# A change to a kernel

A Trainium2 kernel in Tile. Each change is traced through the code before it is run; then its result is given, and at the end why.

## The inputs

From the reference program:

~~~python
kernel_name = 'mk_prb_d1_jaxref_r4_e641d0'
_drawn_inputs = setup_inputs
def setup_inputs(seed: int=0):
    np.random.seed(seed)
    _w = jnp.asarray
    def _L0_attn_setup():
        import jax, jax.numpy as jnp
        import numpy as np
        B, S, H, NH = (1, 1024, 256, 16)
        DH = H // NH
        def _split_heads(x):
            b, s, h = x.shape
            return jnp.transpose(x.reshape(b, s, NH, DH), (0, 2, 1, 3))
        key = jax.random.key(seed)
        ks = jax.random.split(key, 9)
        sc = 0.02
        return {'queries': jax.random.normal(ks[0], (B, S, H), jnp.float32), 'keys': jax.random.normal(ks[1], (B, S, H), jnp.float32), 'values': jax.random.normal(ks[2], (B, S, H), jnp.float32), 'Wq_w': jax.random.normal(ks[3], (H, H), jnp.float32) * sc, 'Wq_b': jax.random.normal(ks[4], (H,), jnp.float32) * sc, 'Wk_w': jax.random.normal(ks[5], (H, H), jnp.float32) * sc, 'Wk_b': jax.random.normal(ks[6], (H,), jnp.float32) * sc, 'Wv_w': jax.random.normal(ks[7], (H, H), jnp.float32) * sc, 'Wv_b': jax.random.normal(ks[8], (H,), jnp.float32) * sc}
    _L0_attn_in = _L0_attn_setup()
    def _L0_ffn_setup():
        import jax, jax.numpy as jnp
        import numpy as np
        MAX_VAL = 100.0
        key = jax.random.key(seed)
        k1, k2, k3 = jax.random.split(key, 3)
        B, S, D_IN, D_OUT = (4, 2048, 256, 256)
        x = jax.random.normal(k1, (B, S, D_IN), dtype=jnp.float32)
        weights = jax.random.normal(k2, (D_OUT, D_IN), dtype=jnp.float32)
        scale = jnp.ones((D_OUT,), dtype=jnp.float32)
        bias = jax.random.normal(k3, (D_OUT,), dtype=jnp.float32)
        return {'x': x, 'weights': weights, 'scale': scale, 'bias': bias}
    _L0_ffn_in = _L0_ffn_setup()
    _d = {'L0_attn_queries': _L0_attn_in['queries'], 'L0_attn_keys': _L0_attn_in['keys'], 'L0_attn_values': _L0_attn_in['values'], 'L0_attn_Wq_w': _L0_attn_in['Wq_w'], 'L0_attn_Wq_b': _L0_attn_in['Wq_b'], 'L0_attn_Wk_w': _L0_attn_in['Wk_w'], 'L0_attn_Wk_b': _L0_attn_in['Wk_b'], 'L0_attn_Wv_w': _L0_attn_in['Wv_w'], 'L0_attn_Wv_b': _L0_attn_in['Wv_b'], 'L0_ffn_weights': _L0_ffn_in['weights'], 'L0_ffn_scale': _L0_ffn_in['scale'], 'L0_ffn_bias': _L0_ffn_in['bias']}
    _x0 = _d['L0_attn_queries']
    _d['L0_attn_queries'] = jax.random.normal(jax.random.fold_in(jax.random.key(seed), 1), (16, 1024, 256), dtype=_x0.dtype)
    del _x0
    return _d
def setup_inputs(seed=0):
    import zlib
    import numpy as np
    out = dict(_drawn_inputs(seed))
    spreads = {'L0_ffn_scale': (1.0, 0.2)}
    factors = {'L0_attn_keys': 8.0,
     'L0_attn_values': 8.0,
     'L0_attn_Wq_w': 8.0,
     'L0_attn_Wq_b': 8.0,
     'L0_attn_Wk_w': 8.0,
     'L0_attn_Wk_b': 55.889,
     'L0_attn_Wv_w': 8.0,
     'L0_attn_Wv_b': 64.0}
    for name, (base, spread) in spreads.items():
        noise = np.random.default_rng([zlib.crc32(name.encode()), seed]).standard_normal(out[name].shape)
        drawn = base * np.exp(spread * noise) if base else spread * noise
        out[name] = jnp.asarray(drawn.astype(out[name].dtype))
    for name, factor in factors.items():
        out[name] = (out[name] * factor).astype(out[name].dtype)
    return out
~~~

## The kernel

This version passes the check below. Lines that stand in the diff are not repeated here, as marked.

~~~python
from contextlib import ExitStack
import concourse.bass as bass
import concourse.tile as tile
from concourse import mybir
from concourse.masks import make_identity
from concourse._compat import with_exitstack
F32 = mybir.dt.float32
F32R = mybir.dt.float32r
AF = mybir.ActivationFunctionType
ALU = mybir.AluOpType
AX = mybir.AxisListType
# ... lines 12 to 19 stand in the diff
        self._tc, self._engine = tc, engine
    def __getattr__(self, name):
        method = getattr(self._engine, name)
        def call(*args, **kwargs):
            return self._tc.keep_in_program_order(method(*args, **kwargs))
        return call
@with_exitstack
def kernel_body(
    ctx: ExitStack,
    tc: tile.TileContext,
    x_in: bass.AP,
    keysT: bass.AP,
    valuesT: bass.AP,
    wqT: bass.AP,
    bq: bass.AP,
    wkT: bass.AP,
    bk: bass.AP,
    wvT: bass.AP,
    bv: bass.AP,
    wfT: bass.AP,
    fscale: bass.AP,
    fbias: bass.AP,
    out: bass.AP,
    NB: int,
):
    nc = tc.nc
    S = 1024
    H = 256
    NH = 16
    DH = 16
    HALF = 512
    NTT = S // P
    NG = NH // 4
    NHG = NB * NG * 2
    NSTEP = NHG * NTT
    RMAX = 3 * DH
    RALL = RMAX + 2
    cp = ctx.enter_context(tc.tile_pool(name="cp", bufs=1))
    ld = ctx.enter_context(tc.tile_pool(name="ld", bufs=2))
    wk = ctx.enter_context(tc.tile_pool(name="wk", bufs=2))
    pr_ = ctx.enter_context(tc.tile_pool(name="probs", bufs=10))
    dr = ctx.enter_context(tc.tile_pool(name="dr", bufs=2, space=DRAM))
    ps = ctx.enter_context(tc.tile_pool(name="ps", bufs=3, space=PSUM))
    psm = ctx.enter_context(tc.tile_pool(name="psm", bufs=2, space=PSUM))
    psa = ctx.enter_context(tc.tile_pool(name="psa", bufs=1, space=PSUM))
    pe = InOrder(tc, nc.tensor)
    ve = InOrder(tc, nc.vector)
    ac = InOrder(tc, nc.scalar)
    sy = InOrder(tc, nc.sync)
# ... lines 69 to 79 stand in the diff
        queue.dma_start(
# ... lines 81 to 207 stand in the diff
            jj = hb * 2 + j2
            n = 0
# ... lines 210 to 221 stand in the diff
            acc,
            fsc.unsqueeze(1).to_broadcast([P, 2, H]),
            ALU.mult,
        )
    def residual(b, e, xn, y):
        xt = x_tiles[b, e]
        po.tensor_tensor(y, y, fbi.unsqueeze(1).to_broadcast([P, 4, H]), ALU.add)
        po.tensor_scalar(y, y, -100.0, 100.0, ALU.max, ALU.min)
# ... lines 230 to 256 stand in the diff
    def run_due(step):
        for k in sorted(agenda):
            if k <= step:
                for fn, args in agenda.pop(k):
# ... lines 261 to 279 stand in the diff
            bx["y"] = wk.tile([P, 4, H], F32, name="y", bufs=1)
# ... lines 281 to 318 stand in the diff
        b, g = divmod(bg, NG)
        pr, jj = divmod(t, 4)
        if t == 0 and part == 0:
            mts[hg] = wk.tile([P, 2, 2, 4, 2], F32, name="mt")
        t_q = QB[b, g]
        mp = psm.tile([P, 2, HALF], F32, name="mp")
        for par in range(2):
# ... lines 326 to 337 stand in the diff
        m1 = wk.tile([P, 16], F32, name="m1")
        ve.tensor_reduce(m1, mt.rearrange("p a c j t -> p (a c j) t"), AX.X, ALU.max)
        return m1
    def c_path(hg, m1):
        bg, e = divmod(hg, 2)
        b, g = divmod(bg, NG)
        tp = ps.tile([16, P], F32, name="ps")
        pe.transpose(tp, m1, ident)
        ch = wk.tile([16, 2, P], F32R, name="ch")
        ac.mul(ch[:, 0], tp, -1.0)
# ... lines 348 to 363 stand in the diff
        bg, e = divmod(hg, 2)
        b, g = divmod(bg, NG)
        pr, par = divmod(j, 2)
# ... lines 367 to 374 stand in the diff
        pt = pr_.tile([P, HALF], F32, name="pt")
        ac.activation(pt, sp, AF.Exp, scale=0.25)
        probs[n, j] = pt
# ... lines 378 to 384 stand in the diff
                    probs.pop((n, j)),
                    start=(t == 0),
                    stop=(t == NTT - 1),
                    tile_position=(0, j * 32),
                )
    avs = {}
    numer = {}
    rzb = {}
    def av_evac(hg):
        bg, e = divmod(hg, 2)
        if e == 0:
            avs[bg] = wk.tile([P, S], F32, name="avs")
        ac.copy(
            avs[bg][:, e * HALF : (e + 1) * HALF].rearrange("q (p jj) -> q jj p", jj=4),
            avp.rearrange("q (jj p) -> q jj p", jj=4),
        )
    def norm_gather(bg):
        b, g = divmod(bg, NG)
        m, gp = divmod(g, 2)
        a = avs.pop(bg)
        if gp == 0:
            numer[b, m] = wk.tile([P, S], F32, name="numer", bufs=1)
            rzb[b, m] = wk.tile([P, S], F32, name="rzb", bufs=1)
        nt = numer[b, m]
        z = wk.tile([P, 32], F32, name="z")
        for j in range(4):
            sy.dma_start(
                z[j * 32 : (j + 1) * 32],
# ... lines 413 to 421 stand in the diff
        ve.reciprocal(rz, zs.pop(bg))
        rd = dr.tile([4, S], F32, name="rd")
        sy.dma_start(rd.rearrange("j (q s) -> (j q) s", s=32), rz)
        rds[bg] = rd
    def norm_bcast(bg):
        b, g = divmod(bg, NG)
# ... lines 428 to 544 stand in the diff
            return
        m_unit(k, part)
        if part == 1:
            if k % NTT == NTT - 1:
# ... lines 549 to 555 stand in the diff
    def a_next(n):
        if not 0 <= n < NSTEP:
            return
        av_unit(n)
# ... lines 560 to 581 stand in the diff
                c_next()
            elif c == "D":
                run_due(dd.pop(0))
    run_due(NSTEP + 100)
    assert not agenda
_INS = [
    "L0_attn_queries",
    "L0_attn_keys",
    "L0_attn_values",
    "L0_attn_Wq_w",
    "L0_attn_Wq_b",
    "L0_attn_Wk_w",
    "L0_attn_Wk_b",
    "L0_attn_Wv_w",
    "L0_attn_Wv_b",
    "L0_ffn_weights",
    "L0_ffn_scale",
    "L0_ffn_bias",
]
_TRANSPOSED = {
    "L0_attn_keys",
    "L0_attn_values",
    "L0_attn_Wq_w",
    "L0_attn_Wk_w",
# ... lines 606 to 611 stand in the diff
        args.append(
            nc.dram_tensor(name, a.shape, mybir.dt.from_np(a.dtype), kind="ExternalInput").ap()
        )
    args.append(
        nc.dram_tensor("out_0_dram", (nb, 1024, 256), F32, kind="ExternalOutput").ap()
    )
    with tile.TileContext(nc) as tc:
        kernel_body(tc, *args, nb)
def kernel(**inputs):
    import numpy as np
    import concourse.bacc as bacc
    from concourse.bass_utils import run_bass_kernel_spmd
    nc = bacc.Bacc("TRN2", target_bir_lowering=False, num_devices=1)
    arrays = {}
    for name in _INS:
# ... lines 627 to 632 stand in the diff
    return r.results[0]["out_0_dram"]
~~~

## The check

Each version is built for the chip and then run in the instruction-level simulator with its race detector on. The run must end, and the outputs must be finite and agree with the reference within bounds. A version can fail by a data race, a semaphore race, a deadlock, NaN or inf, wrong values, a read of memory that it has not written, or a refusal by the build. The simulator fills memory that was never written with NaN and refuses most reads of bytes that still belong to an earlier tile. Tile gives a tile its slot at its first write; tiles of one tag take their slots in the order in which the code first writes them, while other ready work may be reordered; a deadlock over slots is found when the kernel is built.

## Change 1, to the kernel above

~~~diff
--- before.py
+++ after.py
@@ -12,8 +12,10 @@
 PSUM = bass.MemoryType.PSUM
 DRAM = bass.MemoryType.DRAM
 P = 128
-LEAD = 12
-PATTERN = "DSASMSMSDCSASMSMS"
+LEAD = 10
+EXTRA = 4
+PATTERN = "DSMSMSSADCSMSMSSA"
+RAMP = "DSMSMSSADCSMSMSSMA"
 AV_LAG = 1
 class InOrder:
     def __init__(self, tc, engine):
@@ -69,11 +71,20 @@
     po = InOrder(tc, nc.gpsimd)
     ident = cp.tile([P, P], F32, name="ident")
     make_identity(nc, ident)
+    pick_z = cp.tile([P, 4 * DH], F32, name="pick_z")
+    pick_n = cp.tile([P, 4 * DH], F32, name="pick_n")
+    def make_picks():
+        cols = ident.rearrange("k (j r) -> k j r", r=32)
+        for t, src in (
+            (pick_z, cols[:, :, DH : DH + 1].to_broadcast([P, 4, DH])),
+            (pick_n, cols[:, :, 0:DH]),
+        ):
+            po.tensor_copy(t.rearrange("k (j d) -> k j d", d=DH), src)
     nhalf = cp.tile([P, 4], F32, name="nhalf")
     po.memset(nhalf, -0.5)
     def column(src, name):
         t = cp.tile([P, 2], F32, name=name)
-        ac.dma_start(t, src.rearrange("(m p) -> p m", p=P))
+        sy.dma_start(t, src.rearrange("(m p) -> p m", p=P))
         return t
     def load_x(b, e, queue):
         t = ld.tile([P, 4, H], F32, name="xres", bufs=4)
@@ -81,127 +92,179 @@
             t, x_in[b, e * HALF : (e + 1) * HALF, :].rearrange("(p jj) c -> p jj c", jj=4)
         )
         return t
-    def fetch_w(src, queue, name, bufs):
-        raw = wk.tile([P, 2, H], F32, name=name, bufs=bufs)
-        queue.dma_start(raw, src.rearrange("(k p) o -> p k o", p=P))
-        return raw
-    def split_w(raw, parts):
-        ve.tensor_copy(parts[0], raw)
-        ve.tensor_tensor(parts[1], raw, parts[0].bitcast(F32), ALU.subtract)
-        return parts
-    def fetch_T(src, e, queue, raw):
+    def fetch_w(src, raw):
+        sy.dma_start(raw, src.rearrange("(k p) o -> p k o", p=P))
+    def fetch_T(src, e, raw):
+        sy.dma_start(
+            raw, src.rearrange("(k p) s -> p k s", p=P)[:, :, e * HALF : (e + 1) * HALF]
+        )
+    def split(raw, hi, lo, hi_eng, lo_eng):
         for k in range(2):
-            queue.dma_start(raw[k], src[k * P : (k + 1) * P, e * HALF : (e + 1) * HALF])
-    def split_T(raw, hi, lo, lo_eng):
-        for k in range(2):
-            ac.copy(hi[k], raw[k])
-            lo_eng.tensor_tensor(lo[k], raw[k], hi[k].bitcast(F32), ALU.subtract)
+            (hi_eng.copy if hi_eng is ac else hi_eng.tensor_copy)(hi[k], raw[:, k])
+            lo_eng.tensor_tensor(lo[k], raw[:, k], hi[k].bitcast(F32), ALU.subtract)
         return hi, lo
     def halves(t):
         return [t[:, 0], t[:, 1]]
     def spare():
         t = pr_.tile([P, HALF], F32R, name="pt")
         return t
-    def spare_w():
-        return [spare().rearrange("p (k o) -> p k o", k=2) for _ in range(2)]
     PRODS = ((0, 0), (0, 1), (1, 0))
-    def proj_T(w, xT, bias, m, dst, fast):
+    def proj_T(w, xT, bias, m, dst, engs):
         acc = ps.tile([P, HALF], F32, name="ps")
         n = 0
         for a, c in PRODS:
             for k in range(2):
                 pe.matmul(
-                        acc,
-                        w[a][:, k, m * P : (m + 1) * P],
-                        xT[c][k],
-                        start=(n == 0),
-                        stop=(n == 5),
-                    )
+                    acc,
+                    w[a][k][:, m * P : (m + 1) * P],
+                    xT[c][k],
+                    start=(n == 0),
+                    stop=(n == 5),
+                )
                 n += 1
+        hi_eng, lo_eng = engs
         q32 = wk.tile([P, HALF], F32, name="q32")
         ac.activation(q32, acc, AF.Relu, bias=bias[:, m : m + 1])
-        if fast:
+        if hi_eng is ac:
             ac.activation(dst[:, 0], acc, AF.Relu, bias=bias[:, m : m + 1])
-            ve.tensor_tensor(dst[:, 1], q32, dst[:, 0].bitcast(F32), ALU.subtract)
+        elif hi_eng is ve:
+            ve.tensor_scalar(dst[:, 0], acc, bias[:, m : m + 1], 0.0, ALU.add, ALU.max)
         else:
-            po.tensor_copy(dst[:, 0], q32)
-            po.tensor_tensor(dst[:, 1], q32, dst[:, 0].bitcast(F32), ALU.subtract)
+            hi_eng.tensor_copy(dst[:, 0], q32)
+        lo_eng.tensor_tensor(dst[:, 1], q32, dst[:, 0].bitcast(F32), ALU.subtract)
     SEG_Q = (0, 1, 0)
     SEG_K = (0, 0, 1)
-    KB = cp.tile([P, NH // 2, 2, S], F32R, name="KB")
+    KB = cp.tile([P, 2, 2, 2, 2, 2, HALF], F32R, name="KB")
     V = cp.tile([P, NTT, NH, DH + 1], F32, name="V")
     avp = psa.tile([P, HALF], F32, name="avp")
-    QBS = [cp.tile([P, 2, S], F32R, name=f"QB{i}") for i in range(3)]
-    k_hl = dr.tile([2, H, S], F32, name="k_hl", bufs=1)
+    QBS = [cp.tile([P, 2, 2, HALF], F32R, name=f"QB{i}") for i in range(3)]
+    k_hl = dr.tile([2, 2, H, HALF], F32, name="k_hl", bufs=1)
     x_tiles = {}
-    def k_proj(e, m, fast=False):
-        kk = wk.tile([P, 2, HALF], F32R, name="qsp")
-        proj_T(WkT, kT[e], bkc, m, kk, fast)
+    def k_proj(e, m, engs=(po, po), stored=(0, 1)):
+        kk = wk.tile([P, 2, HALF], F32R, name="qsp", bufs=3)
+        proj_T(WkT, kT[e], bkc, m, kk, engs)
+        for h in stored:
+            hl_store(k_hl[:, e], kk, m, h)
+        return kk
+    def hl_store(dst, src, m, h):
+        r0 = m * P + h * 64
         sy.dma_start(
-            k_hl[:, m * P : (m + 1) * P, e * HALF : (e + 1) * HALF].rearrange("l p s -> p l s"),
-            kk.bitcast(F32),
-        )
-    def kb_load(m):
+            dst[:, r0 : r0 + 64].rearrange("l p s -> p l s"),
+            src[h * 64 : (h + 1) * 64].bitcast(F32),
+        )
+    def expand(dst, src, g, halves_, seg_of):
         for par in range(2):
+            r0 = g * 64 + par * 32
             for seg in range(3):
+                r = par * 64 + seg * DH
                 sy.dma_start(
-                    KB[
-                        par * 64 + seg * DH : par * 64 + (seg + 1) * DH,
-                        m * 4 : m * 4 + 4,
-                        par,
-                    ].bitcast(F32),
-                    k_hl[SEG_K[seg], m * P : (m + 1) * P].rearrange(
-                        "(hp par d) s -> par d hp s", par=2, d=DH
-                    )[par],
+                    dst(r, par).bitcast(F32),
+                    src[seg_of[seg], halves_, r0 : r0 + 32].rearrange(
+                        "e (d pr) s -> d e (pr s)", pr=2
+                    ),
                 )
-    def zero_rows(m):
-        for hp in range(m * 4, m * 4 + 4):
+    def kb_load(g, e0=0, e1=2):
+        def dst(r, par):
+            return KB[r : r + DH, par, g // 2, e0:e1, g % 2].rearrange(
+                "d e pr s -> d e (pr s)"
+            )
+        expand(dst, k_hl, g, slice(e0, e1), SEG_K)
+    def zero_rows(g):
+        for e in range(2):
             for par in range(2):
-                po.memset(KB[64 - par * 64 : 128 - par * 64, hp, par].bitcast(F32), 0.0)
-    def fill_pads():
-        ones = wk.tile([DH, S], F32, name="avs")
-        zeros = wk.tile([DH, S], F32, name="y", bufs=1)
-        po.memset(ones, 1.0)
-        po.memset(zeros, 0.0)
+                po.memset(
+                    KB[64 - par * 64 : 128 - par * 64, par, g // 2, e, g % 2].bitcast(F32), 0.0
+                )
+    def sel_tile(seg_of):
+        t = pr_.tile([P, 2, 2, P], F32R, name="pt")
+        ve.memset(t.bitcast(F32), 0.0)
+        cols = ident[:, 0:64].rearrange("k (par d pr) -> k par d pr", par=2, pr=2)
+        for pr in range(2):
+            for seg in range(3):
+                ve.tensor_copy(
+                    t[:, pr, seg_of[seg]].rearrange("k (par r) -> k par r", par=2)[
+                        :, :, seg * DH : (seg + 1) * DH
+                    ],
+                    cols[:, :, :, pr],
+                )
+        return t
+    def spread(sel, pr, hl):
+        acc = ps.tile([P, HALF], F32, name="ps")
+        for part in range(2):
+            pe.matmul(acc, sel[:, pr, part], hl[:, part], start=(part == 0), stop=(part == 1))
+        return acc
+    def k_spread(e, kk):
+        for pr in range(2):
+            acc = spread(sel_k, pr, kk)
+            ac.copy(KB[0:RMAX, 0, 0, e, 0, pr], acc[0:RMAX])
+            ve.tensor_copy(KB[64 : 64 + RMAX, 1, 0, e, 0, pr], acc[64 : 64 + RMAX])
+    def q_spread(qsp):
+        QB[0, 0] = QBS[0]
+        for pr in range(2):
+            acc = spread(sel_q, pr, qsp)
+            if pr == 0:
+                ac.copy(QBS[0][:, 0, pr], acc)
+            else:
+                ve.tensor_copy(QBS[0][:, 0, pr], acc)
+    def pad_tile(value):
+        t = pr_.tile([DH, HALF], F32, name="pt")
+        po.memset(t, value)
+        return t
+    def pad_keys(ones):
         for par in range(2):
-            r = par * 64 + RMAX
             sy.dma_start(
-                KB[r : r + DH, :, par].bitcast(F32),
-                ones.unsqueeze(1).to_broadcast([DH, NH // 2, S]),
+                KB[par * 64 + RMAX : (par + 1) * 64, par]
+                .rearrange("r m e g pr s -> r (m e g pr) s")
+                .bitcast(F32),
+                ones.unsqueeze(1).to_broadcast([DH, 16, HALF]),
             )
-            for qb in QBS:
-                sy.dma_start(
-                    qb[r : r + DH].bitcast(F32), zeros.unsqueeze(1).to_broadcast([DH, 2, S])
-                )
-    def ln_stats(b, e):
-        xt = x_tiles[b, e]
-        st = wk.tile([P, 4, 6], F32, name="bnst")
+    def pad_queries(i, zeros=None):
+        if zeros is None:
+            zeros = wk.tile([DH, HALF], F32, name="avs")
+            po.memset(zeros, 0.0)
+        for par in range(2):
+            sy.dma_start(
+                QBS[i][par * 64 + RMAX : (par + 1) * 64]
+                .rearrange("r e pr s -> r (e pr) s")
+                .bitcast(F32),
+                zeros.unsqueeze(1).to_broadcast([DH, 4, HALF]),
+            )
+    def ln_stats(b, e, jj):
+        bx = boxes.setdefault((b, e), {})
+        if jj == 0:
+            bx["st"] = wk.tile([P, 4, 6], F32, name="bnst")
+        ve.bn_stats(bx["st"][:, jj], x_tiles[b, e][:, jj])
+    def ln_scale(b, e):
+        bx = boxes[b, e]
         mv = wk.tile([P, 4, 2], F32, name="bnmv")
         for jj in range(4):
-            ve.bn_stats(st[:, jj], xt[:, jj])
-        for jj in range(4):
-            ve.bn_aggr(mv[:, jj], st[:, jj])
+            ve.bn_aggr(mv[:, jj], bx["st"][:, jj])
         vpe = wk.tile([P, 4], F32, name="vpe")
         po.tensor_scalar(vpe, mv[:, :, 1], 1e-5, None, ALU.add)
         rs = wk.tile([P, 4], F32, name="rs")
         po.tensor_tensor(rs, vpe, nhalf, ALU.pow)
-        return mv, rs
-    def ln_apply(b, e, mv, rs, fast):
+        bx["ln"] = mv, rs
+    def ln_apply(b, e, mv, rs, eng):
         xt = x_tiles[b, e]
         xn = wk.tile([P, 4, H], F32, name="xn")
         for jj in range(4):
-            (ve if fast else po).tensor_scalar(
+            eng.tensor_scalar(
                 xn[:, jj], xt[:, jj], mv[:, jj, 0:1], rs[:, jj : jj + 1], ALU.subtract, ALU.mult
             )
         return xn
-    def transposed(xn, xT, k):
+    def transposed(xn, xT, k, hi_eng, lo_eng):
         tp = ps.tile([P, HALF], F32, name="ps")
         for jj in range(4):
-            pe.transpose(
-                    tp[:, jj * P : (jj + 1) * P], xn[:, jj, k * P : (k + 1) * P], ident
-                )
-        ac.copy(xT[:, 0, k], tp)
-        ve.tensor_tensor(xT[:, 1, k], tp, xT[:, 0, k].bitcast(F32), ALU.subtract)
+            pe.transpose(tp[:, jj * P : (jj + 1) * P], xn[:, jj, k * P : (k + 1) * P], ident)
+        src = tp
+        if lo_eng is po:
+            src = wk.tile([P, HALF], F32, name="q32")
+            ac.copy(src, tp)
+        if hi_eng is ac:
+            ac.copy(xT[:, 0, k], tp)
+        else:
+            hi_eng.tensor_copy(xT[:, 0, k], src)
+        lo_eng.tensor_tensor(xT[:, 1, k], src, xT[:, 0, k].bitcast(F32), ALU.subtract)
     def ffn(xT, y, hb):
         acc = ps.tile([P, 2, H], F32, name="ps")
         for j2 in range(2):
@@ -210,12 +273,12 @@
             for c in range(2):
                 for k in range(2):
                     pe.matmul(
-                            acc[:, j2],
-                            xT[:, c, k, jj * P : (jj + 1) * P],
-                            WfT[:, k],
-                            start=(n == 0),
-                            stop=(n == 3),
-                        )
+                        acc[:, j2],
+                        xT[:, c, k, jj * P : (jj + 1) * P],
+                        WfT[:, k],
+                        start=(n == 0),
+                        stop=(n == 3),
+                    )
                     n += 1
         ve.tensor_tensor(
             y[:, hb * 2 : hb * 2 + 2],
@@ -230,27 +293,12 @@
         po.tensor_tensor(xt, xt, xn, ALU.add)
         po.tensor_tensor(xt, xt, y, ALU.add)
     q_hl = {}
-    def q_store(b, e, m, qsp):
-        if b not in q_hl:
-            q_hl[b] = dr.tile([2, H, S], F32, name="q_hl")
-        sy.dma_start(
-            q_hl[b][:, m * P : (m + 1) * P, e * HALF : (e + 1) * HALF].rearrange("l p s -> p l s"),
-            qsp.bitcast(F32),
-        )
     QB = {}
-    def qb_load(b, g, e0, e1):
-        if (b, g) not in QB:
-            QB[b, g] = QBS[(b * NG + g) % 3]
-        t = QB[b, g]
-        c0, c1 = e0 * HALF, e1 * HALF
-        for par in range(2):
-            for seg in range(3):
-                sy.dma_start(
-                    t[par * 64 + seg * DH : par * 64 + (seg + 1) * DH, :, c0:c1].bitcast(F32),
-                    q_hl[b][SEG_Q[seg], g * 64 : (g + 1) * 64, c0:c1].rearrange(
-                        "(pr par d) s -> par d pr s", par=2, d=DH
-                    )[par],
-                )
+    def qb_load(b, g, e0=0, e1=2):
+        QB[b, g] = QBS[(b * NG + g) % 3]
+        def dst(r, par):
+            return QB[b, g][r : r + DH, e0:e1].rearrange("d e pr s -> d e (pr s)")
+        expand(dst, q_hl[b], g, slice(e0, e1), SEG_Q)
     agenda = {}
     def at(step, fn, *args):
         agenda.setdefault(step, []).append((fn, args))
@@ -261,19 +309,31 @@
                     fn(*args)
     boxes = {}
     def st_stats(b, e):
-        boxes[b, e] = {"ln": ln_stats(b, e)}
-    def st_apply(b, e, fast=False):
+        for jj in range(4):
+            ln_stats(b, e, jj)
+        ln_scale(b, e)
+    def st_apply(b, e, eng=po):
         bx = boxes[b, e]
-        bx["xn"] = ln_apply(b, e, *bx["ln"], fast)
+        bx["xn"] = ln_apply(b, e, *bx["ln"], eng)
         bx["xT"] = wk.tile([P, 2, 2, HALF], F32R, name="xT")
-    def st_trans(b, e, k):
-        transposed(boxes[b, e]["xn"], boxes[b, e]["xT"], k)
-    def st_proj(b, e, m, fast=False):
+    def st_trans(b, e, k, engs=(po, po)):
+        transposed(boxes[b, e]["xn"], boxes[b, e]["xT"], k, *engs)
+    def st_proj(b, e, m, engs=(po, po), stored=(0, 1)):
         xT = boxes[b, e]["xT"]
-        qsp = wk.tile([P, 2, HALF], F32R, name="qsp")
+        qsp = wk.tile([P, 2, HALF], F32R, name="qsp", bufs=3)
         parts = [[xT[:, c, k] for k in range(2)] for c in range(2)]
-        proj_T(WqT, parts, bqc, m, qsp, fast)
-        q_store(b, e, m, qsp)
+        proj_T(WqT, parts, bqc, m, qsp, engs)
+        if b not in q_hl:
+            q_hl[b] = dr.tile([2, 2, H, HALF], F32, name="q_hl")
+        for h in stored:
+            hl_store(q_hl[b][:, e], qsp, m, h)
+        boxes[b, e]["qsp", m] = qsp
+        return qsp
+    def st_store(b, e, m):
+        sy.dma_start(
+            q_hl[b][:, e, m * P : (m + 1) * P].rearrange("l p s -> p l s"),
+            boxes[b, e].pop(("qsp", m)).bitcast(F32),
+        )
     def st_ffn(b, e, hb):
         bx = boxes[b, e]
         if hb == 0:
@@ -281,38 +341,35 @@
         ffn(bx["xT"], bx["y"], hb)
     def st_res(b, e):
         residual(b, e, boxes[b, e]["xn"], boxes[b, e]["y"])
-    def v_split(e):
-        parts = QBS[1 + e].rearrange("p a (k s) -> p a k s", k=2)
-        vT.append(split_T(v_raw[e], halves(parts[:, 0]), halves(parts[:, 1]), ve))
-    vT = []
-    def vprep(e):
+    v32s = {}
+    def vprep(e, hb):
         vt = vT[e]
-        for hb in range(2):
-            acc = ps.tile([P, 2, H], F32, name="ps")
-            for j2 in range(2):
-                tt = hb * 2 + j2
-                n = 0
-                for c, a in PRODS:
-                    for k in range(2):
-                        pe.matmul(
-                                acc[:, j2],
-                                vt[c][k][:, tt * P : (tt + 1) * P],
-                                WvT[a][:, k],
-                                start=(n == 0),
-                                stop=(n == 5),
-                            )
-                        n += 1
-            v32 = wk.tile([P, 2, H], F32, name="q32")
-            ac.copy(v32, acc)
-            po.tensor_tensor(v32, v32, bvr.unsqueeze(1).to_broadcast([P, 2, H]), ALU.add)
-            t0 = e * 4 + hb * 2
-            po.tensor_scalar(
-                V[:, t0 : t0 + 2, :, 0:DH],
-                v32.rearrange("p t (h d) -> p t h d", d=DH),
-                0.0,
-                None,
-                ALU.max,
-            )
+        acc = ps.tile([P, 2, H], F32, name="ps")
+        for j2 in range(2):
+            tt = hb * 2 + j2
+            n = 0
+            for c, a in PRODS:
+                for k in range(2):
+                    pe.matmul(
+                        acc[:, j2],
+                        vt[c][k][:, tt * P : (tt + 1) * P],
+                        WvT[a][k],
+                        start=(n == 0),
+                        stop=(n == 5),
+                    )
+                    n += 1
+        v32 = wk.tile([P, 2, H], F32, name="q32")
+        ac.copy(v32, acc)
+        po.tensor_tensor(v32, v32, bvr.unsqueeze(1).to_broadcast([P, 2, H]), ALU.add)
+        t0 = e * 4 + hb * 2
+        v32s[t0] = v32
+    def vrelu(e, hb):
+        t0 = e * 4 + hb * 2
+        ac.activation(
+            V[:, t0 : t0 + 2, :, 0:DH],
+            v32s.pop(t0).rearrange("p t (h d) -> p t h d", d=DH),
+            AF.Relu,
+        )
     def m_unit(nm, part):
         hg, t = divmod(nm, NTT)
         bg, e = divmod(hg, 2)
@@ -326,12 +383,12 @@
             r0 = par * 64
             pe.matmul(
                     mp[:, par],
-                    t_q[r0 : r0 + RMAX, pr, e * HALF + jj * P : e * HALF + (jj + 1) * P],
-                    KB[r0 : r0 + RMAX, g * 2 + pr, par, part * HALF : (part + 1) * HALF],
+                    t_q[r0 : r0 + RMAX, e, pr, jj * P : (jj + 1) * P],
+                    KB[r0 : r0 + RMAX, par, g // 2, part, g % 2, pr],
                     start=True,
                     stop=True,
                 )
-        ve.tensor_reduce(mts[hg][:, pr, :, jj, part], mp, AX.X, ALU.max)
+        ve.tensor_reduce(mts[hg][:, :, pr, jj, part], mp, AX.X, ALU.max)
     mts = {}
     def row_max(hg):
         mt = mts.pop(hg)
@@ -348,16 +405,15 @@
         ve.scalar_tensor_tensor(
             ch[:, 1], tp, -1.0, ch[:, 0].bitcast(F32), ALU.mult, ALU.subtract
         )
-        cd = dr.tile([2, 4, HALF], F32, name="cd")
-        sy.dma_start(cd.rearrange("l j (jj p) -> (j jj) l p", p=P), ch.bitcast(F32))
-        t_q = QB[b, g]
         for par in range(2):
-            sy.dma_start(
-                t_q[par * 64 + RMAX : par * 64 + RALL, :, e * HALF : (e + 1) * HALF].bitcast(
-                    F32
-                ),
-                cd.rearrange("l (pr par) s -> par l pr s", par=2)[par],
-            )
+            for part in range(2):
+                row = par * 64 + RMAX + part
+                sy.dma_start(
+                    QB[b, g][row : row + 1, e]
+                    .rearrange("o pr (jj p) -> o (pr jj) p", p=P)
+                    .bitcast(F32),
+                    ch[par * 8 : (par + 1) * 8, part].bitcast(F32),
+                )
     probs = {}
     def s_unit(n, j):
         hg, t = divmod(n, NTT)
@@ -367,8 +423,8 @@
         sp = ps.tile([P, HALF], F32, name="ps")
         pe.matmul(
                 sp,
-                KB[:, g * 2 + pr, par, t * P : (t + 1) * P],
-                QB[b, g][:, pr, e * HALF : (e + 1) * HALF],
+                KB[:, par, g // 2, t // 4, g % 2, pr, (t % 4) * P : (t % 4 + 1) * P],
+                QB[b, g][:, e, pr],
                 start=True,
                 stop=True,
             )
@@ -378,7 +434,7 @@
     def av_unit(n):
         hg, t = divmod(n, NTT)
         g = (hg // 2) % NG
-        for j in range(4):
+        for j in reversed(range(4)):
             pe.matmul(
                     avp[j * 32 : j * 32 + DH + 1],
                     V[:, t, g * 4 + j, :],
@@ -413,9 +469,8 @@
                 a[j * 32 + DH : j * 32 + DH + 1].rearrange("o (q s) -> o q s", s=32),
             )
         for j in range(4):
-            sy.dma_start(
-                nt[gp * 64 + j * DH : gp * 64 + (j + 1) * DH], a[j * 32 : j * 32 + DH]
-            )
+            r = gp * 64 + j * DH
+            sy.dma_start(nt[r : r + DH], a[j * 32 : j * 32 + DH])
         zs[bg] = z
     def norm_recip(bg):
         rz = wk.tile([P, 32], F32, name="rz")
@@ -428,117 +483,168 @@
         m, gp = divmod(g, 2)
         zt, rd = rzb[b, m], rds.pop(bg)
         for j in range(4):
-            sy.dma_start(
-                zt[gp * 64 + j * DH : gp * 64 + (j + 1) * DH],
-                rd[j : j + 1, :].to_broadcast([DH, S]),
-            )
-    def norm_finish(b, m):
-        nt, zt = numer.pop((b, m)), rzb.pop((b, m))
-        xt = x_tiles.pop((b, m)).rearrange("p jj c -> p (jj c)")
-        po.tensor_tensor(nt, nt, zt, ALU.mult)
-        po.tensor_tensor(nt, nt, xt, ALU.add)
-        sy.dma_start(
-            out[b, m * HALF : (m + 1) * HALF, :].rearrange("(p jj) c -> p (jj c)", jj=4), nt
-        )
+            r = gp * 64 + j * DH
+            sy.dma_start(zt[r : r + DH], rd[j : j + 1].to_broadcast([DH, S]))
+    def norm_finish(b, m, r0, r1):
+        nt, zt, xt = numer[b, m], rzb[b, m], x_tiles[b, m].rearrange("p jj c -> p (jj c)")
+        rows = slice(r0, r1)
+        po.tensor_tensor(nt[rows], nt[rows], zt[rows], ALU.mult)
+        po.tensor_tensor(nt[rows], nt[rows], xt[rows], ALU.add)
+        sy.dma_start(out_rows(b, m)[rows], nt[rows])
+    def out_rows(b, m):
+        return out[b, m * HALF : (m + 1) * HALF, :].rearrange("(p jj) c -> p (jj c)", jj=4)
     def normalize(n, bg):
         b, g = divmod(bg, NG)
         at(n + 1, norm_gather, bg)
         at(n + 4, norm_recip, bg)
         at(n + 6, norm_bcast, bg)
-        if g % 2 == 1:
-            at(n + 9, norm_finish, b, g // 2)
+        if bg == NB * NG - 2:
+            at(n + 9, norm_finish, b, g // 2, 0, 64)
+        elif g % 2 == 1:
+            at(n + 9, norm_finish, b, g // 2, 0, P)
+    def last_half(bg, e):
+        b, g = divmod(bg, NG)
+        m = g // 2
+        nt, zt, xt = numer[b, m], rzb[b, m], x_tiles[b, m].rearrange("p jj c -> p (jj c)")
+        zp = ps.tile([P, HALF], F32, name="ps")
+        np_ = ps.tile([P, HALF], F32, name="ps")
+        a = avs[bg][:, e * HALF : (e + 1) * HALF]
+        pe.matmul(zp[64:P], pick_z, a, start=True, stop=True)
+        pe.matmul(np_[64:P], pick_n, a, start=True, stop=True)
+        for c0, eng in ((0, po), (H, ve)):
+            cols = slice(e * HALF + c0, e * HALF + c0 + H)
+            y, z, x = nt[64:P, cols], zt[64:P, cols], xt[64:P, cols]
+            ve.reciprocal(z, zp[64:P, c0 : c0 + H])
+            ve.tensor_tensor(y, np_[64:P, c0 : c0 + H], z, ALU.mult)
+            eng.tensor_tensor(y, y, x, ALU.add)
+            sy.dma_start(out_rows(b, m)[64:P, cols], y)
     zs, rds = {}, {}
     ve.memset(avp, 1.0)
-    zero_rows(0)
-    x_tiles[0, 0] = load_x(0, 0, sy)
-    wk_raw = fetch_w(wkT, ac, "q32", 2)
+    def pair(name, bufs=2, dtype=F32):
+        t = wk.tile([P, 2, HALF], dtype, name=name, bufs=bufs)
+        return t
     k_raw = []
     for e in range(2):
-        raw = wk.tile([P, 2, HALF], F32, name="xn")
-        k_raw.append(halves(raw))
-    fetch_T(keysT, 0, sy, k_raw[0])
+        raw = ld.tile([P, 2, HALF], F32, name="xres", bufs=4)
+        k_raw.append(raw)
+    x_tiles[0, 0] = load_x(0, 0, sy)
+    wk_raw = wk.tile([P, 2, H], F32, name="q32")
+    wq_raw = wk.tile([P, 2, H], F32, name="q32")
+    fetch_w(wkT, wk_raw)
+    fetch_T(keysT, 0, k_raw[0])
     bkc = column(bk, "bkc")
+    fetch_w(wqT, wq_raw)
     bqc = column(bq, "bqc")
-    fetch_T(keysT, 1, sy, k_raw[1])
-    wq_raw = fetch_w(wqT, ac, "q32", 2)
-    x_tiles[0, 1] = load_x(0, 1, ac)
-    v_raw = []
-    for name in ("numer", "rzb"):
-        raw = wk.tile([P, 2, HALF], F32, name=name, bufs=1)
-        v_raw.append(halves(raw))
-    fetch_T(valuesT, 0, ac, v_raw[0])
-    wv_raw = fetch_w(wvT, ac, "y", 1)
-    fetch_T(valuesT, 1, ac, v_raw[1])
+    fetch_T(keysT, 1, k_raw[1])
+    v_raw = [pair("numer", 1), pair("rzb", 1)]
+    fetch_T(valuesT, 0, v_raw[0])
+    wv_raw = wk.tile([P, 2, H], F32, name="avs")
+    fetch_w(wvT, wv_raw)
+    x_tiles[0, 1] = load_x(0, 1, sy)
+    wk_parts = wk.tile([P, 2, 2, H], F32R, name="y", bufs=1)
+    wv_parts = wk.tile([P, 2, 2, H], F32R, name="avs")
+    wq_parts = cp.tile([P, 2, 2, H], F32R, name="WqT")
+    bvr = cp.tile([P, H], F32, name="bvr")
+    def parts_of(t):
+        return halves(t[:, 0]), halves(t[:, 1])
+    sel_k = sel_tile((0, 0, 1))
+    sel_q = sel_tile((0, 1, 0))
+    ones, zeros = pad_tile(1.0), pad_tile(0.0)
+    vT = []
+    def v_split(e, hi_eng, lo_eng):
+        vT.append(
+            split(v_raw[e], [spare(), spare()], [spare(), spare()], hi_eng, lo_eng)
+        )
+    st_stats(0, 0)
+    WkT = split(wk_raw, *parts_of(wk_parts), ac, ve)
+    kT = [split(k_raw[0], *parts_of(QBS[2]), ac, ve)]
+    st_apply(0, 0, ve)
+    WqT = split(wq_raw, *parts_of(wq_parts), ac, ve)
+    kk0 = k_proj(0, 0, (ac, ve), ())
+    st_trans(0, 0, 0, (ac, ve))
+    st_trans(0, 0, 1, (ac, ve))
+    k_spread(0, kk0)
+    sy.dma_start(bvr, bv.unsqueeze(0).to_broadcast([P, H]))
+    fetch_T(valuesT, 1, v_raw[1])
+    kT.append(split(k_raw[1], *parts_of(QBS[1]), ac, ve))
+    st_stats(0, 1)
+    st_apply(0, 1, po)
+    qsp0 = st_proj(0, 0, 0, (ac, ve), ())
+    kk1 = k_proj(1, 0, (ac, ve), ())
+    q_spread(qsp0)
+    k_spread(1, kk1)
+    hl_store(k_hl[:, 0], kk0, 0, 1)
+    hl_store(k_hl[:, 1], kk1, 0, 1)
+    hl_store(q_hl[0][:, 0], qsp0, 0, 1)
+    WvT = split(wv_raw, *parts_of(wv_parts), ac, po)
+    v_split(0, ac, po)
+    po.memset(V[:, :, :, DH : DH + 1], 1.0)
     fsc = cp.tile([P, H], F32, name="fsc")
     fbi = cp.tile([P, H], F32, name="fbi")
-    bvr = cp.tile([P, H], F32, name="bvr")
-    ac.dma_start(bvr, bv.unsqueeze(0).to_broadcast([P, H]))
-    WkT = split_w(wk_raw, spare_w())
-    kT = [split_T(k_raw[0], [spare(), spare()], [spare(), spare()], ve)]
-    st_stats(0, 0)
-    zero_rows(1)
-    po.memset(V[:, :, :, DH : DH + 1], 1.0)
-    kT.append(split_T(k_raw[1], [spare(), spare()], [spare(), spare()], ve))
-    k_proj(0, 0, True)
-    st_apply(0, 0, True)
-    k_proj(1, 0, True)
-    kb_load(0)
-    WqT = split_w(wq_raw, [cp.tile([P, 2, H], F32R, name=f"WqT{a}") for a in range(2)])
-    st_trans(0, 0, 0)
-    st_trans(0, 0, 1)
-    st_stats(0, 1)
-    st_proj(0, 0, 0, True)
-    qb_load(0, 0, 0, 1)
-    st_apply(0, 1, True)
-    v_split(0)
-    st_trans(0, 1, 0)
-    st_trans(0, 1, 1)
-    wv_parts = wk.tile([P, 2, 2, H], F32R, name="avs")
-    WvT = split_w(wv_raw, halves(wv_parts))
-    st_proj(0, 1, 0, True)
-    qb_load(0, 0, 1, 2)
-    v_split(1)
-    vprep(0)
-    vprep(1)
     WfT = cp.tile([P, 2, H], F32R, name="WfT")
-    def late_loads():
-        wf_raw = wk.tile([P, 2, H], F32, name="q32")
-        sy.dma_start(wf_raw, wfT.rearrange("(k p) o -> p k o", p=P))
-        wf_s = wk.tile([P, 2, H], F32, name="q32")
-        ve.tensor_scalar(wf_s, wf_raw, 0.0, 2.0, ALU.is_ge, ALU.mult)
-        ve.tensor_scalar(WfT, wf_s, -1.0, None, ALU.add)
+    wf = []
+    def ffn_loads():
+        raw = wk.tile([P, 2, H], F32, name="avs")
+        fetch_w(wfT, raw)
+        wf.append(raw)
         for t, src in ((fsc, fscale), (fbi, fbias)):
             sy.dma_start(t, src.unsqueeze(0).to_broadcast([P, H]))
+    def ffn_signs():
+        w = wf[0]
+        po.tensor_scalar(w, w, 0.0, 2.0, ALU.is_ge, ALU.mult)
+        po.tensor_scalar(WfT, w, -1.0, None, ALU.add)
     L0 = -LEAD
-    at(L0 + 2, k_proj, 0, 1)
-    at(L0 + 3, fill_pads)
-    at(L0 + 4, k_proj, 1, 1)
-    at(L0 + 5, kb_load, 1)
-    at(1, late_loads)
-    at(3, st_proj, 0, 0, 1)
-    at(5, st_proj, 0, 1, 1)
-    at(7, st_ffn, 0, 0, 0)
-    at(9, st_ffn, 0, 0, 1)
-    at(10, st_res, 0, 0)
+    at(L0, kb_load, 1)
+    at(L0 + 3, st_trans, 0, 1, 0, (ac, po))
+    at(L0 + 3, st_trans, 0, 1, 1, (ac, po))
+    at(L0 + 3, pad_keys, ones)
+    at(L0 + 3, pad_queries, 0, zeros)
+    at(L0 + 5, st_proj, 0, 1, 0, (ac, po))
+    at(L0 + 5, qb_load, 0, 0, 1, 2)
+    at(L0 + 5, zero_rows, 0)
+    at(L0 + 5, v_split, 1, ac, po)
+    at(L0 + 6, ffn_loads)
+    at(L0 + 6, zero_rows, 1)
+    at(1, vprep, 1, 0)
+    at(1, vprep, 1, 1)
+    at(2, vrelu, 1, 0)
+    at(3, vrelu, 1, 1)
+    at(1, pad_queries, 1)
+    at(6, pad_queries, 2)
+    at(3, k_proj, 0, 1)
+    at(4, kb_load, 2)
+    at(5, kb_load, 3)
+    at(6, st_proj, 0, 0, 1)
+    at(8, st_proj, 0, 1, 1)
+    at(-1, ffn_signs)
+    at(10, st_ffn, 0, 0, 0)
+    at(12, st_ffn, 0, 0, 1)
+    at(13, st_res, 0, 0)
+    at(-2, zero_rows, 2)
     at(16, st_ffn, 0, 1, 0)
     at(18, st_ffn, 0, 1, 1)
     at(19, st_res, 0, 1)
+    at(2, zero_rows, 3)
+    at(60, make_picks)
     def fetch_x(b, e):
         x_tiles[b, e] = load_x(b, e, sy)
     def begin_batch(b):
         n0 = (b - 1) * 64
         for e in range(2):
-            n = n0 + (9 if b == 1 else 4) + (16 if b == 1 else 18) * e
-            at(n, fetch_x, b, e)
-            at(n + 3, st_stats, b, e)
-            at(n + 4, st_apply, b, e)
-            at(n + 8, st_trans, b, e, 0)
-            at(n + 9, st_trans, b, e, 1)
-            at(n + 11, st_proj, b, e, 0)
-            at(n + 13, st_proj, b, e, 1)
-            at(n + 15, st_ffn, b, e, 0)
-            at(n + 17, st_ffn, b, e, 1)
-            at(n + 18, st_res, b, e)
+            n = n0 + (11 if b == 1 else 4) + 18 * e
+            at(n - 2, fetch_x, b, e)
+            for jj in range(4):
+                at(n + 2 + jj, ln_stats, b, e, jj)
+            at(n + 6, ln_scale, b, e)
+            at(n + 6, st_apply, b, e)
+            at(n + 11, st_trans, b, e, 0)
+            at(n + 12, st_trans, b, e, 1)
+            for m in range(2):
+                at(n + 16 + 2 * m, st_proj, b, e, m, (po, po), ())
+                at(n + 18 + 2 * m, st_store, b, e, m)
+            at(n + 19, st_ffn, b, e, 0)
+            at(n + 21, st_ffn, b, e, 1)
+            at(n + 22, st_res, b, e)
     pend = {}
     def m_next(k, part):
         if k >= NSTEP:
@@ -549,7 +655,7 @@
                 pend[k // NTT] = row_max(k // NTT)
             nxt = k // 16 + 1
             if k % 16 == 11 and nxt < NB * NG:
-                qb_load(nxt // NG, nxt % NG, 0, 2)
+                qb_load(nxt // NG, nxt % NG)
     def c_next():
         for hg in list(pend):
             c_path(hg, pend.pop(hg))
@@ -560,22 +666,38 @@
         if n % NTT == NTT - 1:
             hg = n // NTT
             av_evac(hg)
-            if hg % 2 == 1:
+            if hg >= NHG - 2:
+                at(n + 1, last_half, hg // 2, hg % 2)
+            elif hg % 2 == 1:
                 normalize(n, hg // 2)
-    for n0 in range(-LEAD, NSTEP + AV_LAG, 2):
-        if 0 <= n0 < NSTEP - 64 and n0 % 64 == 0:
+    units = iter([(k, part) for k in range(NSTEP) for part in range(2)])
+    def m_token():
+        unit = next(units, None)
+        if unit:
+            m_next(*unit)
+    for k in range(LEAD):
+        run_due(k - LEAD)
+        m_token()
+        c_next()
+        m_token()
+    vprep(0, 0)
+    vprep(0, 1)
+    vrelu(0, 0)
+    k_proj(1, 1, (ac, po))
+    vrelu(0, 1)
+    for n0 in range(0, NSTEP + AV_LAG, 2):
+        if n0 < NSTEP - 64 and n0 % 64 == 0:
             begin_batch(n0 // 64 + 1)
-        ms = [(n0 + LEAD + i // 2, i % 2) for i in range(4)]
-        ss = [(n0 + i // 4, i % 4) for i in range(8)]
+        ss = [(n0 + i // 4, 3 - i % 4) for i in range(8)]
         aa = [n0 - AV_LAG, n0 + 1 - AV_LAG]
         dd = [n0, n0 + 1]
-        for c in PATTERN:
+        for c in RAMP if n0 < 2 * EXTRA else PATTERN:
             if c == "S":
                 n, j = ss.pop(0)
-                if 0 <= n < NSTEP:
+                if n < NSTEP:
                     s_unit(n, j)
             elif c == "M":
-                m_next(*ms.pop(0))
+                m_token()
             elif c == "A":
                 a_next(aa.pop(0))
             elif c == "C":
@@ -606,6 +728,12 @@
     "L0_attn_Wv_w",
     "L0_ffn_weights",
 }
+_PERMUTED = {
+    "L0_attn_Wq_w": (4, 1, 2, 2, 16),
+    "L0_attn_Wq_b": (4, 1, 2, 2, 16),
+    "L0_attn_Wk_w": (4, 1, 2, 2, 16),
+    "L0_attn_Wk_b": (4, 1, 2, 2, 16),
+}
 def build(nc, arrays, nb):
     args = []
     for name, a in arrays.items():
@@ -627,6 +755,10 @@
         a = np.asarray(inputs[name])
         if name in _TRANSPOSED:
             a = a.reshape(a.shape[-2:]).T
+        if name in _PERMUTED:
+            r = a.reshape(a.shape[:-1] + _PERMUTED[name])
+            r = np.moveaxis(r, (-2, -1, -4, -3), (-4, -3, -2, -1))
+            a = r.reshape(a.shape)
         arrays[f"in_{name}_dram"] = np.ascontiguousarray(a)
     build(nc, arrays, arrays["in_L0_attn_queries_dram"].shape[0])
     r = run_bass_kernel_spmd(nc, [arrays], core_ids=[0])
~~~

### Trace

1. The hunks in order:
- Constants: LEAD 10, EXTRA 4, new PATTERN and RAMP.
- `pick_z`/`pick_n` in cp; columns load on `sy`.
- Split/projection helpers take engine pairs. KB becomes [P,par,g//2,e,g%2,pr,512], QBS [P,e,pr,512], `k_hl`/`q_hl` [l,e,H,512]; `qsp` has 3 bufs.
- `sel_tile`, `spread`, new pads; LayerNorm is split into steps.
- `qb_load` and `st_store`; `vprep`/`vrelu` split.
- `m_unit`, `c_path`, `s_unit` re-indexed; `cd` bounce removed.
- `norm_finish` by rows; `last_half` for the last group.
- Start-up, agenda, prologue and main loop rewritten; `_PERMUTED` host permutation.

2. Permutation. Old column index is (g,1,pr,par,d), since head = g*4+pr*2+par. `moveaxis` with sources (-2,-1,-4,-3) gives (g,par,d,1,pr), so a column is g*64+par*32+2d+pr. `expand` takes `r0 = g * 64 + par * 32`, 32 rows as "(d pr)". They agree, for biases too. (pr s) merges because the rows are contiguous in DRAM.

3. Selector. `cols` puts identity column par*32+2d+pr at output par*64+seg*16+d in plane `seg_of[seg]`. `spread` sums the hi and lo planes, so rows are hi,hi,lo for K and hi,lo,hi for Q, as SEG_K and SEG_Q require. The unused columns come from the memset to zero, and both planes of `kk0` are finite. `k_spread` copies 48 rows from starts 0 and 64, `q_spread` all 128; KB g=0 and QBS[0] e=0 are filled.

4. Are all KB and QB bytes written before full-height reads in `s_unit`? KB g=1: `at(L0, kb_load, 1)` reads `k_hl` rows 64..127, stored for both e by the two `hl_store(..., 0, 1)`. g=2,3: `k_proj(1,1)` precedes the main loop, `k_proj(0,1)` is step 3, and loads are steps 4 and 5. Opposite halves are zeroed at -5, -4, -2 and 2; `pad_keys` fills the other 16 rows. QBS[0] e=1 is loaded at -5 after `st_proj(0,1,0)` at that step; its first use is k=8 in prologue trip -2. Pads of QBS[0] come at -7, before `c_path` in trip k=8. All covered.

5. QBS[1] and QBS[2] first hold kT[1] and kT[0]. kT[1] is last read by `k_proj(1, 1, (ac, po))` before the loop; `pad_queries(1)` is step 1 and `qb_load(0,1)` is at k=11, token 24, the last but one M of n0=0, after the second D. kT[0] is last read at step 3; pad at 6, load at k=27 (token 56, n0=14). Its source rows for m=1 are stored at steps 6 and 8.

6. Token counts. The prologue spends 20 tokens; RAMP has 5 M for n0=0,2,4,6, reaching 40; PATTERN has 8 S, 4 M, 2 A, 2 D, 1 C. hg=0 ends at k=7, and `c_next` at trip k=8 handles it. hg=1 ends with token 32, the second M of n0=4, before that trip's C; its S units start at n=8. hg=2 ends with token 48 in n0=10, C in n0=12, S at n=16. Ordered.

7. Is `q_hl[1]` complete at `qb_load(1,0)`? That is k=59 part 1, token 120. After n0=8+2i the count is 44+4i, so i=19 and n0=46, fourth M. For b=1, e=1, n=29: proj m=0 at 45, `st_store` at 29+18=47. The second D of n0=46 runs step 47, before the third and fourth M. Just in time. Later batches have n=n0+22, store at +40, load at +46. m=1 is first needed by group 2.

8. Slots of "pt" (10): sel_k, sel_q, ones, zeros, four for vT[0]; four for vT[1] come at -5, after both sels had their last read. In n0=0 the first four probabilities find vT[0] released by `vprep(0,*)`; vT[1] goes at step 1. Later at most eight are held.

9. Slots of "q32" (2): `vprep(0,0)` and `vprep(0,1)` hold both; `vrelu(0,0)` stands before `k_proj(1,1)`, which needs one. At step 1 both are taken again; `vrelu(1,0)` is step 2, and at step 3 `vrelu(1,1)` was registered ahead of `k_proj(0,1)`. V tiles 4..7 are ready by step 3, read from `av_unit(4)` in n0=4. No cycle.

10. Other tags. "avs": ffn raw follows `wv_raw`; the zeros at step 1 follow `vprep(1,1)` and `ffn_signs`. "y": `wk_parts` is read until step 3, y starts at 10. "numer"/"rzb": v_raw is read until -5, the gather is at 16. "xres": two k_raw and two x; x(2,0) at 66 needs x(0,0), finished at 40; x(2,1) at 84 needs 72. "qsp": kk0, qsp0, kk1 fill three, released by stores before the next. xn(1,0) at 17 needs the residual of step 13. All releases precede in program order.

11. SBUF bytes per partition: cp 65536+8704+24576+4096+2048+3072+512+512+96=109152; xres 16384; pt 20480; q32 4096, xn 8192, avs 8192, y 4096, numer and rzb 8192, xT 16384, qsp 12288, ch 2048, small tiles about 1280. Total 210784 against 212992 (the Trainium skill gives about 208 KiB usable). It fits by about 2 KiB. PSUM stays 3+4+1 banks.

12. `c_path`. `mts[hg][:, :, pr, jj, part]` makes m1's column par*8+pr*4+jj; `ch[par*8:(par+1)*8, part]` goes to row par*64+48+part as "(pr jj) p". The indices match, and [1,8,128] against [8,128] holds equal elements in equal order. The ones rows pair -hi with row 48 and the residue with row 49.

13. Engine legality: with po, `transposed` and `proj_T` first copy PSUM to q32 through `ac`, so GpSimd never reads PSUM. In `last_half` po only adds SBUF tiles; `ve.tensor_tensor(y, np_..., z, ...)` has one PSUM input, as the Trainium skill's PSUM page requires.

14. `last_half`: picks are built at step 60. `pick_z` repeats row j*32+16, `pick_n` rows j*32+d, giving output row 64+j*16+d, which is numer's layout for gp=1. `avp` was memset to 1.0, so unused rows are finite. `norm_finish(..., 0, 64)` covers the lower rows; the e=1 call at NSTEP is drained by the second D. The output starts at partition 64 without `tile_position`, M=64; the Trainium skill's TensorE page says the column tile follows the output's start, and 64 is allowed. Whether the builder infers it is not printed; `m_unit` likewise leaves the row tile 64 implicit.

15. No fault was found. The riskiest access is `qb_load(1,0)` reading `q_hl[1]`, closed by the second D of n0=46 running step 47 before token 120. Remaining doubt lies in the inferred tile position and the narrow SBUF margin. The forecast is a pass.

Verdict before the run: it passes the check (chance of passing: 77 in 100).

### Result

The version passed the check.

## Why change 1 passed

A near version deadlocked:

~~~text
DeadlockException: Deadlock detected!
Tile q32_503 (needed by I-504, InstActivation from kernel.py::26) is waiting for a slot of tag 'q32' (without tag= or offset=, a tile's tag is its name) of pool 'wk' (bufs=2); all of that tag's slots are held by q32_476, q32_492.
Tile ps_526 (needed by I-527, InstMatmult from kernel.py::26) is waiting for a slot of tag 'ps' (without tag= or offset=, a tile's tag is its name) of pool 'ps' (bufs=3); all of that tag's slots are held by ps_496, ps_510, ps_518.
If the tiles on a line above must be live at the same time, raise bufs= for their tag or give some of them another tag.
[cut]
~~~

From that version to this one:

~~~diff
--- before.py
+++ after.py
@@ -568,4 +568,6 @@
     fetch_T(valuesT, 1, v_raw[1])
     kT.append(split(k_raw[1], *parts_of(QBS[1]), ac, ve))
+    st_stats(0, 1)
+    st_apply(0, 1, po)
     qsp0 = st_proj(0, 0, 0, (ac, ve), ())
     kk1 = k_proj(1, 0, (ac, ve), ())
@@ -575,7 +577,5 @@
     hl_store(k_hl[:, 1], kk1, 0, 1)
     hl_store(q_hl[0][:, 0], qsp0, 0, 1)
-    WvT = split(wv_raw, *parts_of(wv_parts), po, po)
-    st_stats(0, 1)
-    st_apply(0, 1, po)
+    WvT = split(wv_raw, *parts_of(wv_parts), ac, po)
     v_split(0, ac, po)
     po.memset(V[:, :, :, DH : DH + 1], 1.0)
@@ -596,16 +596,14 @@
     L0 = -LEAD
     at(L0, kb_load, 1)
-    at(L0 + 2, st_trans, 0, 1, 0, (ac, po))
-    at(L0 + 2, st_trans, 0, 1, 1, (ac, po))
+    at(L0 + 3, st_trans, 0, 1, 0, (ac, po))
+    at(L0 + 3, st_trans, 0, 1, 1, (ac, po))
     at(L0 + 3, pad_keys, ones)
     at(L0 + 3, pad_queries, 0, zeros)
-    at(L0 + 4, st_proj, 0, 1, 0, (ac, po))
-    at(L0 + 4, qb_load, 0, 0, 1, 2)
-    at(L0 + 4, zero_rows, 0)
+    at(L0 + 5, st_proj, 0, 1, 0, (ac, po))
+    at(L0 + 5, qb_load, 0, 0, 1, 2)
+    at(L0 + 5, zero_rows, 0)
     at(L0 + 5, v_split, 1, ac, po)
     at(L0 + 6, ffn_loads)
     at(L0 + 6, zero_rows, 1)
-    at(0, vrelu, 0, 0)
-    at(1, vrelu, 0, 1)
     at(1, vprep, 1, 0)
     at(1, vprep, 1, 1)
@@ -685,5 +683,7 @@
     vprep(0, 0)
     vprep(0, 1)
+    vrelu(0, 0)
     k_proj(1, 1, (ac, po))
+    vrelu(0, 1)
     for n0 in range(0, NSTEP + AV_LAG, 2):
         if n0 < NSTEP - 64 and n0 % 64 == 0:
~~~

The tightest place is tag `q32`, which `wk` gives two slots. `vprep(0, 0)` and `vprep(0, 1)` each put a `v32` there, and each is held until its `vrelu`, an `ac.activation`, has read it. `k_proj(1, 1, (ac, po))` then needs a third `q32` for `ac.activation(q32, acc, AF.Relu, ...)`. `InOrder` keeps `ac` in program order, so the read that frees a slot must stand before that activation. Here `vrelu(0, 0)` does.

The near version registered the pair as `at(0, vrelu, 0, 0)` and `at(1, vrelu, 0, 1)`, which run only in the loop, behind `k_proj` on `ac`. Its message fits: `q32_503`, an InstActivation, waits while `q32_476` and `q32_492`, likely the two `v32` tiles, hold both slots. The three `ps` tiles are likely the projection's `acc` and two score tiles, all waiting for the blocked `ac`; that line is a consequence.

At step 1 both slots are wanted again by `vprep(1, 0)` and `vprep(1, 1)`; `vrelu(0, 1)` comes earlier. `at(2, vrelu, 1, 0)` frees one of them before `at(3, k_proj, 0, 1)` needs its single slot, so the same cycle does not return; `at(3, vrelu, 1, 1)`, registered ahead of that projection, frees the other.

The slot count is in the code and the message; the in-order rule is in the code's `InOrder`.

The trace in hindsight. The forecast was right. Step 9 decided it: `vrelu(0, 0)` before `k_proj(1, 1, (ac, po))`, and `vrelu(1, 0)` at step 2 before `k_proj(0, 1)` at step 3, are the reasons that hold. The registration order at step 3, which it also names, is true but not needed, since one free slot is enough there. It did not spell out that `ac` is kept in program order, which turns the full tag into a cycle. The recount agrees: tokens 24, 32, 48, 56 and 120, stores at 47, and 210784 bytes against about 208 KiB, a margin of about 2,000. Step 15 ranked `qb_load(1,0)` as riskiest; the near run broke at `q32` instead. The pass settles, for the build and simulator, the SBUF fit and the unstated tile positions that step 14 left to the builder; it settles nothing about a chip.

To carry over. When a producer and its reader are split into separately scheduled calls, count the tag's slots held between them, and where all of them are held check that a freeing read precedes, on an engine kept in program order, the next instruction on it that needs such a slot.
